# A change to a kernel

A Trainium2 kernel in raw Bass. Each change is traced through the code before it is run; then its result is given, and at the end why.

## The inputs

From the reference program:

~~~python
kernel_name = 'mk_xattn_ffn_d1_seqx_r8_2e5a33'
~~~

The reference program's inputs, by name, type and shape:

~~~text
x: float32 [32, 128, 128]
ctx_1024: float32 [32, 128, 128]
_lenS2: int32 [32]
L0_xattn_Wq: float32 [128, 128]
L0_xattn_Wk: float32 [128, 128]
L0_xattn_Wv: float32 [128, 128]
L0_xattn_Wo: float32 [128, 128]
L0_ffn_centroids: float32 [8, 128]
L0_ffn_gamma: float32 [8, 128]
L0_ffn_beta: float32 [8, 128]
L0_ffn_W1: float32 [8, 512, 128]
L0_ffn_b1: float32 [8, 512]
L0_ffn_W2: float32 [8, 128, 512]
L0_ffn_b2: float32 [8, 128]
~~~

## The kernel

This version passes the check below. Parts that the changes do not touch are left out, as marked.

~~~python
import struct
from contextlib import ExitStack
import concourse.bass as bass
from concourse import mybir
F32 = mybir.dt.float32
BF16 = mybir.dt.bfloat16
I32 = mybir.dt.int32
ALU = mybir.AluOpType
ACT = mybir.ActivationFunctionType
AX = mybir.AxisListType
def xattn_ffn_kernel(nc, x_dram, ctx_dram, lens_dram, wq_dram, wk_dram, wv_dram, wo_dram,
                     cent_dram, gamma_dram, beta_dram, w1_dram, b1_dram, w2_dram, b2_dram, out_dram):
    B, S, D = x_dram.shape
    P = 128
    H, DH = 16, D // 16
    CB = 4
    NCH = B // CB
    TOK = CB * S
# ... lines 19 to 26 left out
    QSCALE = float(DH) ** -0.5
    EPS = 1e-5
    ONE_ONE = struct.unpack("<f", struct.pack("<I", 0x3F803F80))[0]
# ... lines 30 to 35 stand in the diff
    GATE, TOKEN = 2 * D, 2 * D + 1
    NOWHERE = 1 << 20
    XT, QQ, CT, KK, VV, FT = 0, 2, 3, 5, 7, 12
# ... lines 39 to 44 stand in the diff
    assert S == P and D == P and DH == 8
    es = ExitStack()
    with es:
        def sb(name, shape, dt=F32):
            return es.enter_context(nc.sbuf_tensor(name, shape, dt))
        def psum(name, shape, dt=F32):
            return es.enter_context(nc.psum_tensor(name, shape, dt))
        def sem(name):
            return es.enter_context(nc.semaphore(name))
# ... lines 54 to 60 stand in the diff
        mask_chunk = sb("mask_chunk", [P, CB], I32)
        xn = sb("xn", [P, CB, D])
        xnT = sb("xnT", [P, TOK])
# ... lines 64 to 86 left out
        x_bias = sb("x_bias", [P, B])
        rstd = sb("rstd", [P, B])
# ... lines 89 to 94 left out
        key_id = sb("key_id", [P, 1])
# ... lines 96 to 114 left out
        f_bias = sb("f_bias", [P, CB])
        f_vare = sb("f_vare", [P, CB])
        f_rstd = sb("f_rstd", [P, CB])
        f_rz = sb("f_rz", [P, CB])
        p_tmp = sb("p_tmp", [P, CB])
        eps_t = sb("eps_t", [P, CB])
        feats = sb("feats", [P, CB, D])
        featsT = sb("featsT", [P, TOK])
        rows = [sb(f"rows{i}", [P, CB, PW]) for i in range(2)]
# ... lines 124 to 130 left out
        before = sb("before", [P, E], BF16)
        place_f = sb("place_f", [P, CB, E])
        place = [sb(f"place{i}", [P, CB], I32) for i in range(2)]
        token_f = sb("token_f", [P, CB])
        expert_id = sb("expert_id", [P, E])
        expert_base = sb("expert_base", [P, E])
# ... lines 137 to 144 stand in the diff
        tiles = sb("tiles", [P, E])
        ones_e = sb("ones_e", [P, E])
        tiles_to = sb("tiles_to", [P, E])
        tile_id = sb("tile_id", [P, NTILE])
        passed = sb("passed", [P, NTILE, E])
        tile_e = sb("tile_e", [P, NTILE, 1])
        tile_b = sb("tile_b", [P, NTILE, 1])
        tile_row = sb("tile_row", [P, NTILE], I32)
        tile_expert = sb("tile_expert", [P, NTILE], I32)
        empty = sb("empty", [P, PW])
        stack_mem = q_stack[0][:, :, :, :].rearrange("p s i t -> p (s i t)").bitcast(F32)
        tile_in = [stack_mem[:, 512 * i:512 * i + PW] for i in range(UN)]
        zT = [oT_raw[:, 0, P * i:P * (i + 1)] for i in range(4)]
        w1_now = w1_rawT
        w2_now = w2_stage[2:4]
        hidT = w2_stage
        y_sum = [oT_raw[:, 1, D * i:D * (i + 1)] for i in range(2)]
        y_out = [xn[:, i] for i in range(4)]
# ... lines 163 to 165 left out
        pj_bank = psum("pj_bank", [P, TOK])
# ... lines 167 to 170 left out
        names = ("weights_in ident_done x_in x_first lens_in ctx_in_s wt_done wt_copied const_done mask_done "
                 "stats_done ln_step ln_pow rstd_ready vare_ready ln_done xn_ready ctx_ready mchunk pj_done xT_ready ctxT_ready "
                 "q_hi k_hi q_rest_r k_rest_r q_mid k_mid q_lo k_lo keep_cols v_done v_ready scr_written "
                 "stack_in s_done max_done m_hi m_rest1 m_mid m_rest2 mp_ready mt_done mT_ready m_written m_in "
                 "st_done exp_done pv_done otraw_ready oq_done zinv_ready on_ready onT_done onT_ready "
                 "wo_done x1_done out_done0 out_done1 out_done2 out_done3 stack_init0 stack_init1 ones_init v_init pool_turn sp_turn "
# ... lines 177 to 183 stand in the diff
        CREDIT = 2
        PV_CREDIT = 4
# ... lines 186 to 191 stand in the diff
            sp.dma_start(lens_i[:, :], lens_dram.rearrange("(o b) -> o b", o=1).broadcast_to([P, B])).then_inc(s["lens_in"], 16)
            sp.dma_start(x_all[:, CB:2 * CB, :], x_dram[CB:2 * CB].rearrange("b t d -> t b d")).then_inc(s["x_first"], 16)
            for i, w in enumerate((wq_dram, wk_dram, wv_dram, wo_dram)):
                sp.dma_start(w_raw[:, i, :], w).then_inc(s["weights_in"], 16)
            def load_ctx(c):
                src = ctx_dram[bass.ds(CB * c, CB)]
                sp.dma_start(ctx_in[:, :, :], src.rearrange("b t d -> t b d")).then_inc(s["ctx_in_s"], 16)
                sp.dma_start(ctx_first[:, :, :], src[:, 0:1, :].rearrange("b o d -> o b d").broadcast_to([P, CB, D])).then_inc(s["ctx_in_s"], 16)
            load_ctx(0)
            with nc.allow_non_contiguous_dma(reason="8 x 128 values"):
                sp.dma_start(gammaT[:, :], gamma_dram.rearrange("e d -> d e")).then_inc(s["vec_in"], 16)
                sp.dma_start(betaT[:, :], beta_dram.rearrange("e d -> d e")).then_inc(s["vec_in"], 16)
            sp.dma_start(cent[:, :], cent_dram).then_inc(s["vec_in"], 16)
            sp.dma_start(b1_in[:, :], b1_dram.rearrange("e (c f) -> (e c) f", f=P)).then_inc(s["vec_in"], 16)
            for c in range(2, NCH, 2):
                sp.dma_start(x_all[:, CB * c:CB * (c + 2), :], x_dram[CB * c:CB * (c + 2)].rearrange("b t d -> t b d")).then_inc(s["x_in"], 16)
            for e in range(4):
                load_expert(sp, e)
            sp.dma_start(b2_row[:, :, :], b2_dram.rearrange("(o e) d -> o e d", o=1).broadcast_to([P, E, D])).then_inc(s["b2_in"], 16)
            def load_stack(r, half, columns):
                q_rows = q_scr.rearrange("(s i d) c t -> i (d c) s t", i=2, d=DH)
                for i in range(2):
                    sp.dma_start(q_stack[r][HROWS * i:HROWS * (i + 1), :, i, columns], q_rows[i][:, :, columns]).then_inc(s["stack_in"], 16)
                sp.dma_start(k_stack[r][0:SROWS, :, columns], k_scr.rearrange("(s i) c t -> (i c) s t", i=16)[:, :, columns]).then_inc(s["stack_in"], 16)
            def step(t, r):
                k = 2 * t + r
                known = isinstance(t, int)
                if not known or 1 <= k <= NCH:
                    if not known or k >= 3:
                        sp.wait_ge(s["st_done"], SLOTS * (k - 2))
                    sp.wait_ge(s["stack_in"], 96 * (k - 1) + 48)
                    sp.sem_inc(s["sp_turn"])
                    load_stack((r + 1) % 2, 1, slice(TOK // 2, TOK))
                if not known or k < NCH - 1:
                    sp.wait_ge(s["pj_done"], 4 * k + 3)
                    sp.sem_inc(s["sp_turn"])
                    load_ctx(k + 1)
                if not known or k < NCH:
                    if not (known and k == 0):
                        sp.wait_ge(s["stack_in"], 96 * k)
                    for scr, parts, ready, times in ((q_scr, q_parts, ("q_hi", "q_mid", "q_lo"), ((0, 1, 3), (1, 1, 2), (2, 1, 1))),
                                                     (k_scr, k_parts, ("k_hi", "k_mid", "k_lo"), ((0, 1, 1), (0, 2, 1), (0, 3, 1)))):
                        at = NT if parts is k_parts else 0
                        for name, (part, n, copies) in zip(ready, times):
                            sp.wait_ge(s[name], k + 1)
                            at = at - n if parts is k_parts else at
                            sp.dma_start(scr[:, at:at + n * copies, :], parts[:, part:part + n, :].broadcast_to([P, n * copies, TOK]) if copies > 1
                                         else parts[:, part:part + n, :]).then_inc(s["scr_written"], 16)
                            at = at + n * copies if parts is q_parts else at
                    sp.wait_ge(s["scr_written"], 96 * (k + 1))
                    if not known or k >= 2:
                        sp.wait_ge(s["st_done"], SLOTS * (k - 2) + SLOTS // 2)
                    if known and k < 2:
                        sp.wait_ge(s[f"stack_init{r}"], 1)
                    sp.sem_inc(s["sp_turn"])
# ... lines 247 to 251 left out
            with sp.Fori(2, NCH // 2 - 1) as t:
                step(t, 0)
                step(t, 1)
# ... lines 255 to 262 stand in the diff
                if not (isinstance(t, int) and t == 0):
                    sp.wait_ge(s["y_ready"], i - UN + 1)
# ... lines 265 to 271 stand in the diff
            with sp.Fori(1, NTILE // UN) as t:
                for q in range(UN):
                    load_tile(t, q)
            for q in range(4):
                sp.wait_ge(s[f"out_done{q}"], 16 * (NTILE // 4))
        @block.gpsimd
        def _(pool):
            def stack_constants(i):
                pool.memset(q_stack[i][:, :, :, :].rearrange("p a b t -> p (a b t)").bitcast(F32), 0.0).then_inc(s[f"stack_init{i}"], 1)
            def deviations(i, bs):
                pool.wait_ge(s["vare_ready"], i + 1)
                pool.tensor_tensor(rstd[:, bs], x_vare[:, bs], neg_half[:, bs], ALU.pow).then_inc(s["ln_pow"], 1)
            pool.iota(key_id[:, :], pattern=[[0, 1]], base=0, channel_multiplier=1,
                      allow_small_or_imprecise_dtypes=True).then_inc(s["const_done"], 1)
# ... lines 286 to 288 left out
            for m in (ident, ident16):
                pool.affine_select(out=m[:, :], in_=m[:, :], compare_op=ALU.not_equal, fill=1.0, base=0,
                                   pattern=[[-1, P]], channel_multiplier=1).then_inc(s["ident_done"], 1)
# ... lines 292 to 296 left out
            def constants():
# ... lines 298 to 300 left out
                pool.memset(empty[:, :], 0.0).then_inc(s["pool_turn"], 1)
# ... lines 302 to 305 left out
                for i in range(2):
                    pool.memset(rows[i][:, :, TOKEN + 1:PW], 0.0)
                pool.memset(upto[:, :], 1.0).then_inc(s["route_init"], 1)
                pool.wait_ge(s["route_init"], 1)
                pool.memset(empty[:, TOKEN:TOKEN + 1].bitcast(I32), NOWHERE).then_inc(s["route_init"], 1)
# ... lines 311 to 323 stand in the diff
                         (p_tmp, p_tmp[:, :], neg_half[:, 0:CB], ALU.pow), (f_rz, p_tmp[:, :], f_rstd[:, :], ALU.mult),
# ... lines 325 to 331 stand in the diff
                    pool.tensor_tensor(out[:, :], a, b, op).then_inc(s["pl_step"], 1)
                assert NPL == len(steps)
            def residual(c, buf):
                if not (isinstance(c, int) and c == 0):
                    pool.wait_ge(s["scattered"], 16 + 16 * CB * (c - 1))
                pool.wait_ge(s["feats_ready"], c + 1)
# ... lines 338 to 344 stand in the diff
                    pool.indirect_dma_start(out=routed, out_offset=bass.IndirectOffsetOnAxis(ap=place[buf][:, b:b + 1], axis=0),
                                            in_=rows[buf][:, b, :], in_offset=None).then_inc(s["scattered"], 16)
            def low_part(k, parts, rest, ready, lo):
                pool.wait_ge(s[ready], k + 1)
                pool.tensor_tensor(parts[:, 2, :], rest[:, :], parts[:, 1, :], ALU.subtract).then_inc(s[lo], 1)
            def keep_columns(c, buf):
                if isinstance(c, int) and c == 0:
                    pool.wait_ge(s["v_init"], 2)
                if not (isinstance(c, int) and c < 2):
                    pool.wait_ge(s["pv_done"], PV_CREDIT + SLOTS * (c - 1))
                pool.sem_inc(s["pool_turn"])
                pool.tensor_copy(v_blk[buf][:, :, :, DH:2 * DH],
                                 keep[:, bass.ds(CB * c, CB)].unsqueeze(2).unsqueeze(3).broadcast_to([P, CB, H, DH])).then_inc(s["keep_cols"], 1)
            def step(t, r):
                k = 2 * t + r
                known = isinstance(t, int)
# ... lines 361 to 374 left out
                step(k // 2, k % 2)
            with pool.Fori(2, NCH // 2) as t:
                step(t, 0)
# ... lines 378 to 387 stand in the diff
                pool.sem_inc(s["pool_turn"])
                pool.indirect_dma_start(out=out_rows, out_offset=bass.IndirectOffsetOnAxis(ap=tile_in[q][:, TOKEN:TOKEN + 1].bitcast(I32), axis=0),
                                        in_=y_out[q % 4], in_offset=None, bounds_check=T - 1, oob_is_err=False).then_inc(s[f"out_done{q % 4}"], 16)
            with pool.Fori(0, NTILE // UN) as t:
# ... lines 392 to 394 left out
        def _(act):
            act.sem_inc(s["exp_done"], CREDIT)
            act.sem_inc(s["otraw_ready"], CREDIT)
            act.wait_ge(s["wt_done"], 1)
            act.activation(wT[:, :, :].rearrange("p a b -> p (a b)"), pj_bank[:, :], ACT.Copy).then_inc(s["wt_copied"], 1)
            def expert_weights(e):
# ... lines 401 to 405 left out
                act.activation(w1_rawT[r][:, :], st_bank[:, r].rearrange("p a b -> p (a b)"), ACT.Copy).then_inc(s["w1raw_ready"], 1)
                act.wait_ge(s["w2t_done"], e + 1)
# ... lines 408 to 419 stand in the diff
                act.activation(oT_raw[:, b % 2, :], pv_bank[:, b % 2, :], ACT.Copy).then_inc(s["otraw_ready"], 1)
            def normed_out(c, b):
                act.wait_ge(s["onT_done"], 1 + CB * c + b + 1)
                act.activation(oT_norm[:, :], misc[:, 0:S], ACT.Copy).then_inc(s["onT_ready"], 1)
            def max_out(c, half):
                act.wait_ge(s["mt_done"], 2 * c + half + 1)
                if not (isinstance(c, int) and c == 0 and half == 0):
                    act.wait_ge(s["m_in"], 16 * (2 * c + half))
                act.activation(mT[:, :], mT_ps, ACT.Copy).then_inc(s["mT_ready"], 1)
# ... lines 429 to 434 left out
            def step(t, r):
                k = 2 * t + r
                known = isinstance(t, int)
                proj, vals, sc = (not known or a <= k < a + NCH for a in (0, 1, 1))
                st, tail, pick = (not known or a <= k < a + NCH for a in (2, 3, 4))
                more = not known or k < NCH - 1
                for pos in range(POS):
# ... lines 442 to 445 left out
                    if proj and pos == XT:
                        act.wait_ge(s["pj_done"], 4 * k + 1)
                        act.activation(xnT[:, :], pj_bank[:, :], ACT.Copy).then_inc(s["xT_ready"], 1)
                    if proj and pos == QQ:
                        act.wait_ge(s["pj_done"], 4 * k + 2)
                        if not (known and k == 0):
                            act.wait_ge(s["scr_written"], 96 * k)
                        act.activation(q_parts[:, 0, :], pj_bank[:, :], ACT.Copy, scale=QSCALE).then_inc(s["q_hi"], 1)
                    if proj and pos == QQ + 2:
                        act.wait_ge(s["q_rest_r"], k + 1)
                        act.activation(q_parts[:, 1, :], q_rest[:, :], ACT.Copy).then_inc(s["q_mid"], 1)
                    if vals and pos == VV:
# ... lines 458 to 462 left out
                        for b in range(CB):
                            act.activation(v_blk[(r + 1) % 2][:, b, :, 0:DH], pj_bank[:, S * b:S * (b + 1)].rearrange("p (h d) -> p h d", h=H),
                                           ACT.Copy, scale=keep[:, bass.ds(CB * (k - 1) + b, 1)]).then_inc(s["v_ready"], 1)
                    if proj and pos == CT:
                        act.wait_ge(s["pj_done"], 4 * k + 3)
                        act.activation(ctxT[r][:, :], pj_bank[:, :], ACT.Copy).then_inc(s["ctxT_ready"], 1)
                    if proj and pos == KK:
                        act.wait_ge(s["pj_done"], 4 * k + 4)
                        act.activation(k_parts[:, 0, :], pj_bank[:, :], ACT.Copy).then_inc(s["k_hi"], 1)
                    if proj and pos == KK + 2:
                        act.wait_ge(s["k_rest_r"], k + 1)
                        act.activation(k_parts[:, 1, :], k_rest[:, :], ACT.Copy).then_inc(s["k_mid"], 1)
                    if st and pos in (5, 9, 13):
                        outputs_out(k - 2, (pos - 5) // 4)
                    if tail and pos == 1:
# ... lines 478 to 480 left out
                    if tail and pos in (0, 4):
# ... lines 482 to 488 left out
                    if st and pos == 4:
                        max_rows(k - 2, 1, r)
# ... lines 491 to 513 stand in the diff
            act.activation(b1T[:, :], pj_bank[:, 64:64 + E * FC], ACT.Copy).then_inc(s["vecT_ready"], 1)
            for e in range(E_FIRST):
                expert_weights(e)
# ... lines 517 to 525 left out
            def fetch_w1(t, q):
                i = UN * t + q
                e = act.value_load(tile_expert[0:1, bass.ds(i, 1)], min_val=0, max_val=E - 1)
                if not (isinstance(t, int) and i < 2):
                    act.wait_ge(s["up_done1"], i - 1)
                act.activation(w1_now[q % 2][:, :], w1T[:, bass.ds(e, 1), :].rearrange("p o n -> p (o n)"), ACT.Copy).then_inc(s["w1_here"], 1)
            def turned_z(t, q):
                i = UN * t + q
                act.wait_ge(s["zt_done"], i + 1)
                if not (isinstance(t, int) and i < 4):
                    act.wait_ge(s["up_done1"], i - 3)
                act.activation(zT[q % 4], (misc, pj_bank)[q % 2][:, 0:P], ACT.Copy).then_inc(s["zT_ready"], 1)
            def hidden(t, q):
                i = UN * t + q
                e = act.value_load(tile_expert[0:1, bass.ds(i, 1)], min_val=0, max_val=E - 1)
                act.wait_ge(s["up_done1"], i + 1)
                if not (isinstance(t, int) and i < 2):
                    act.wait_ge(s["down_done"], i - 1)
                for c in SIDES[1]:
# ... lines 545 to 553 stand in the diff
                    if not (last and q == UN - 1):
                        fetch_w1(t if q < UN - 1 else t + 1, (q + 1) % UN)
                    hidden(t, q)
# ... lines 557 to 559 left out
            with act.Fori(1, NTILE // UN - 1) as t:
                tiles_of(t, False)
            tiles_of(NTILE // UN - 1, True)
        @block.vector
        def _(dve):
            dve.sem_inc(s["max_done"], CREDIT)
            dve.sem_inc(s["x1_done"], 1)
# ... lines 567 to 574 left out
            dve.tensor_scalar(masked_f[:, :], lens_f[:, :], key_id[:, 0:1], None, ALU.is_le).then_inc(s["mchunk"], 1)
            dve.wait_ge(s["mchunk"], 3)
            dve.tensor_tensor(tmp_a[:, :], masked_f[:, :], nonempty[:, :], ALU.mult).then_inc(s["mchunk"], 1)
            dve.wait_ge(s["mchunk"], 4)
            dve.tensor_copy(masked_i[:, :], tmp_a[:, :]).then_inc(s["mchunk"], 1)
            dve.tensor_scalar(keep[:, :], tmp_a[:, :], -1.0, 1.0, ALU.mult, ALU.add).then_inc(s["mask_done"], 1)
            def x_stats(i, lo, hi):
# ... lines 582 to 598 left out
                dve.tensor_tensor(tmp_b[:, bs], stats[:, bs, 2], stats[:, bs, 5], ALU.add).then_inc(s["ln_step"], 1)
                dve.wait_ge(s["ln_step"], n + 1)
                dve.tensor_scalar(x_neg_mean[:, bs], x_neg_mean[:, bs], -0.5, None, ALU.mult)
                dve.scalar_tensor_tensor(out=tmp_a[:, bs], in0=tmp_a[:, bs], scalar=D / 4.0, in1=tmp_a[:, bs], op0=ALU.mult,
                                         op1=ALU.mult).then_inc(s["ln_step"], 1)
                dve.wait_ge(s["ln_step"], n + 2)
                dve.tensor_tensor(tmp_b[:, bs], tmp_b[:, bs], tmp_a[:, bs], ALU.add).then_inc(s["ln_step"], 1)
                dve.wait_ge(s["ln_step"], n + 3)
                dve.tensor_scalar(x_vare[:, bs], tmp_b[:, bs], 1.0 / D, EPS, ALU.mult, ALU.add).then_inc(s["vare_ready"], 1)
# ... lines 608 to 687 left out
            def placing(c, buf, part):
                if part == 0:
                    dve.wait_ge(s["onehot_ready"], c + 1)
                    with nc.allow_low_precision(reason="counts up to 32"):
                        dve.tensor_reduce(here[:, :], onehot[:, :, :].rearrange("p b e -> p e b"), AX.X, ALU.add).then_inc(s["here_ready"], 1)
                    dve.wait_ge(s["rank_done"], c + 1)
                    dve.tensor_tensor(place_f[:, :, :], rank_ps.rearrange("p (b e) -> p b e", e=E),
                                      expert_base[:, :].unsqueeze(1).broadcast_to(wide), ALU.add).then_inc(s["rank_read"], 1)
                    dve.wait_ge(s["gate_exp"], c + 1)
                    dve.tensor_scalar(gate_e[:, :, :], gate_e[:, :, :], 1.0, None, ALU.add).then_inc(s["place_step"], 1)
                if part == 1:
                    dve.wait_ge(s["rank_read"], c + 1)
                    dve.tensor_tensor(place_f[:, :, :], place_f[:, :, :], onehot[:, :, :], ALU.mult).then_inc(s["place_step"], 1)
                    dve.wait_ge(s["here_ready"], c + 1)
                    dve.tensor_tensor(before[:, :], before[:, :], here[:, :], ALU.add).then_inc(s["before_ready"], 1)
                if part == 2:
                    if not (isinstance(c, int) and c == 0):
                        dve.wait_ge(s["scattered"], 16 + 16 * CB * (c - 1))
                    dve.wait_ge(s["place_step"], 2 * c + 2)
                    dve.reciprocal(rows[buf][:, :, GATE:GATE + 1], gate_e[:, :, :])
                    dve.tensor_copy(rows[buf][:, :, TOKEN].bitcast(I32), token_f[:, :]).then_inc(s["row_ready"], 1)
                    with nc.allow_low_precision(reason="whole numbers below 2**24, one of them not zero"):
                        dve.tensor_reduce(place[buf][:, :], place_f[:, :, :], AX.X, ALU.add).then_inc(s["place_ready"], 1)
                    dve.wait_ge(s["row_ready"], c + 1)
                    dve.tensor_scalar(token_f[:, :], token_f[:, :], float(TOK), None, ALU.add).then_inc(s["token_next"], 1)
                    dve.wait_ge(s["token_next"], c + 1)
            def weigh(c, b):
# ... lines 715 to 720 left out
                dve.tensor_tensor(o_norm[:, :, :], oq[:, :, 0:DH], z_inv[:, :, :].broadcast_to([P, H, DH]), ALU.mult).then_inc(s["on_ready"], 1)
            def add_to_x(c, b):
                dve.wait_ge(s["wo_done"], CB * c + b + 1)
                xr = x_all[:, bass.ds(CB * c + b, 1), :].rearrange("p o d -> p (o d)")
                dve.tensor_tensor(xr, misc[:, S:2 * S], xr, ALU.add).then_inc(s["x1_done"], 1)
            def step(t, r):
# ... lines 727 to 729 left out
                st, tail, pick = (not known or a <= k < a + NCH for a in (2, 3, 4))
                more = not known or k < NCH - 1
                for pos in range(POS):
                    if tail and pos in (2, 6):
# ... lines 734 to 736 left out
                    if proj and pos == QQ + 1:
# ... lines 738 to 740 left out
                        dve.scalar_tensor_tensor(out=q_rest[:, :], in0=pj_bank[:, :], scalar=QSCALE, in1=q_parts[:, 0, :],
                                                 op0=ALU.mult, op1=ALU.subtract).then_inc(s["q_rest_r"], 1)
                    if proj and pos == KK + 1:
                        dve.wait_ge(s["k_hi"], k + 1)
                        if not (known and k == 0):
                            dve.wait_ge(s["k_lo"], k)
# ... lines 747 to 754 stand in the diff
                            dve.wait_ge(s["mp_ready"], 2 * (k - 1) + pos // 8)
                        dve.tensor_reduce(neg_max[:, (pos // 4) % 2, SG * (pos % 4):SG * (pos % 4 + 1)], s_bank[:, pos % 2], AX.X, ALU.max,
                                          negate=True).then_inc(s["max_done"], 1)
                    if tail and pos == 14:
                        choose(k - 3, 0)
                    if st and pos in (7, 11, 15):
                        weigh(k - 2, (pos - 7) // 4)
                    if sc and pos % 8 == 7:
# ... lines 763 to 768 stand in the diff
                        normalise_rows(k - 3)
                    if more and pos == 13:
                        dve.wait_ge(s["pj_done"], 4 * k + 3)
# ... lines 772 to 792 left out
            def link(ins):
                n[0] += 1
                ins.then_inc(s["table_step"], 1)
# ... lines 796 to 805 stand in the diff
            link(dve.tensor_tensor_scan(tiles_to[:, :], ones_e[:, :], tiles[:, :], 0.0, ALU.mult, ALU.add))
            wide = [P, NTILE, E]
            link(dve.tensor_tensor(passed[:, :, :], tile_id[:, :].unsqueeze(2).broadcast_to(wide), tiles_to[:, :].unsqueeze(1).broadcast_to(wide), ALU.is_ge))
# ... lines 809 to 818 stand in the diff
                return dve.value_load(tile_expert[0:1, bass.ds(i, 1)], min_val=0, max_val=E - 1)
            def fetch_w2(t, q, e):
                i = UN * t + q
                if not (isinstance(t, int) and i < 2):
                    dve.wait_ge(s["down_done"], i - 1)
                dve.tensor_copy(w2_now[q % 2][:, :], w2T[:, bass.ds(e, 1), :].rearrange("p o n -> p (o n)")).then_inc(s["w2_here"], 1)
            def hidden(t, q, e):
                i = UN * t + q
                dve.wait_ge(s["up_done0"], i + 1)
                if not (isinstance(t, int) and i < 2):
                    dve.wait_ge(s["down_done"], i - 1)
                for c in SIDES[0]:
                    last = dve.tensor_scalar(hidT[q % 2][:, P * c:P * (c + 1)], s_bank[:, q % 2, c, :],
                                             b1T[:, bass.ds(FC * e + c, 1)], 0.0, ALU.add, ALU.max)
                last.then_inc(s["hidT_ready0"], 1)
            def finish(t, q, e):
                i = UN * t + q
                dve.wait_ge(s["down_done"], i + 1)
                dve.tensor_tensor(y_sum[q % 2], pv_bank[:, q % 2, 0:D], b2_row[:, bass.ds(e, 1), :].rearrange("p o n -> p (o n)"),
                                  ALU.add).then_inc(s["ysum_ready"], 1)
# ... lines 839 to 841 left out
                dve.scalar_tensor_tensor(out=y_out[q % 4], in0=y_sum[q % 2], scalar=tile_in[q][:, GATE:GATE + 1],
                                         in1=tile_in[q][:, D:2 * D], op0=ALU.mult, op1=ALU.add).then_inc(s["y_ready"], 1)
# ... lines 844 to 858 left out
        def _(pe):
            pe.sem_inc(s["pv_done"], PV_CREDIT)
            pe.sem_inc(s["oq_done"], CREDIT)
            pe.sem_inc(s["onT_done"], 1)
# ... lines 863 to 915 left out
            def step(t, r):
# ... lines 917 to 919 left out
                st, tail, pick = (not known or a <= k < a + NCH for a in (2, 3, 4))
                for pos in range(POS):
# ... lines 922 to 941 left out
                    if st and pos >= 2:
                        weighed(k - 2, (pos - 2) // 4, (pos - 2) % 4, r)
# ... lines 944 to 950 stand in the diff
                            pe.wait_ge(s["vecT_ready"], 1)
                        elif k:
                            pe.wait_ge(s["v_ready"], CB * (k - 1))
                        for b in range(CB):
                            last = pe.transpose(pj_bank[:, S * b:S * (b + 1)], xn[:, b, :], ident[:, :])
                        last.then_inc(s["pj_done"], 1)
                    if proj and pos == QQ:
                        pe.wait_ge(s["xT_ready"], k + 1)
                        pe.matmul(pj_bank[:, :], wT[:, 0, :], xnT[:, :], start=True, stop=True).then_inc(s["pj_done"], 1)
                    if vals and pos == VV:
                        if proj:
                            pe.wait_ge(s["k_rest_r"], k + 1)
                        else:
                            pe.wait_ge(s["fT_ready"], k - 3)
                        for b in range(CB):
                            last = pe.matmul(pj_bank[:, S * b:S * (b + 1)], ctxT[(r + 1) % 2][:, S * b:S * (b + 1)], wT[:, 2, :], start=True, stop=True)
                        last.then_inc(s["v_done"], 1)
                    if proj and pos == CT:
# ... lines 969 to 972 left out
                        last.then_inc(s["pj_done"], 1)
                    if proj and pos == KK:
                        pe.wait_ge(s["ctxT_ready"], k + 1)
                        pe.matmul(pj_bank[:, :], wT[:, 1, :], ctxT[r][:, :], start=True, stop=True).then_inc(s["pj_done"], 1)
                    if tail and pos == FT:
# ... lines 978 to 980 left out
                        else:
                            pe.wait_ge(s["fT_ready"], k - 3)
                        for b in range(CB):
                            last = pe.transpose(pj_bank[:, S * b:S * (b + 1)], feats[:, b, :], ident[:, :])
                        last.then_inc(s["fT_done"], 1)
# ... lines 986 to 1112 left out
~~~

## The check

Each version is built for the chip and then run in the instruction-level simulator with its race detector on. The run must end, and the outputs must be finite and agree with the reference within bounds. A version can fail by a data race, a semaphore race, a deadlock, NaN or inf, wrong values, a read of memory that it has not written, or a refusal by the build. The simulator fills memory that was never written with NaN and refuses most reads of bytes that still belong to an earlier tile.

## Change 1, to the kernel above

~~~diff
--- before.py
+++ after.py
@@ -30,6 +30,7 @@
     E, F, _ = w1_dram.shape
     FC = F // P
     T = B * S
+    ROOM = T + P
     UN = 8
     NTILE = -(-(T // P + E - 1) // UN) * UN
     PW = 2 * D + 4
@@ -39,6 +40,8 @@
     E_FIRST = 2
     PREPARE = (1, 3, 6, 8, 11, 13)
     SIDES = (range(FC // 2), range(FC // 2, FC))
+    XN_AT = {6: (0, 1), 8: (2,), 10: (3,)}
+    Z_AT = {12: (0,), 14: (1, 2), 15: (3,)}
     NPL = 7
     POS = SLOTS
     STEPS = NCH + 4
@@ -54,7 +57,7 @@
         q_scr = nc.dram_tensor("q_scr", (P, NT, TOK), BF16, kind="Internal").ap()
         k_scr = nc.dram_tensor("k_scr", (P, NT, TOK), BF16, kind="Internal").ap()
         m_scr = nc.dram_tensor("m_scr", (96, S), BF16, kind="Internal").ap()
-        routed = nc.dram_tensor("routed", (E * T + P, PW), F32, kind="Internal").ap()
+        routed = nc.dram_tensor("routed", (E * ROOM + P, PW), F32, kind="Internal").ap()
         x_all = sb("x_all", [P, B, D])
         ctx_in = sb("ctx_in", [P, CB, D])
         ctx_first = sb("ctx_first", [P, CB, D])
@@ -137,8 +140,6 @@
         upto = sb("upto", [P, P], BF16)
         ones16 = sb("ones16", [P, P], BF16)
         count = sb("count", [P, E])
-        c_tmp = sb("c_tmp", [P, E])
-        c_over = sb("c_over", [P, E])
         pad_place = sb("pad_place", [P, E], I32)
         tile_bound = sb("tile_bound", [P, T // P])
         has_tile = sb("has_tile", [P, E, T // P])
@@ -177,7 +178,7 @@
                  "vec_in b2_in w_in0 w_in1 w_in2 w_in3 w1t_done w2t_done w1raw_ready w2T_ready beta_done w1T_ready b1_ready "
                  "route_init stat_step stats_ready route_vars pl_step feats_ready z_ready residual_ready best_ready choice_step here_ready before_ready rank_read fT_done fT_ready score_done "
                  "gate_exp place_step place_ready onehot_ready rank_done row_ready score_read vec_turn moments_read token_next scattered vec_turned vecT_ready "
-                 "count_done table_step pad_ready padded table_ready tile_in0 tile_in1 tile_in2 tile_in3 tile_in4 tile_in5 tile_in6 tile_in7 empty_in "
+                 "count_done table_step pad_ready padded0 padded1 table_ready tile_in0 tile_in1 tile_in2 tile_in3 tile_in4 tile_in5 tile_in6 tile_in7 empty_in "
                  "zt_done zT_ready up_done0 up_done1 w1_here w2_here hidT_ready0 hidT_ready1 down_done ysum_ready y_ready").split()
         s = {n: sem(n) for n in names}
         block = es.enter_context(nc.Block())
@@ -186,6 +187,11 @@
         def load_expert(engine, e):
             engine.dma_start(w1_stage[e % 4][:, :, :], w1_dram[e].rearrange("(c f) d -> f c d", f=P)).then_inc(s[f"w_in{e % 4}"], 16)
             engine.dma_start(w2_stage[e % 4][:, :], w2_dram[e]).then_inc(s[f"w_in{e % 4}"], 16)
+        def pad(engine, i):
+            engine.wait_ge(s["pad_ready"], 1)
+            for e in range(i * E // 2, (i + 1) * E // 2):
+                row = engine.value_load(pad_place[0:1, e:e + 1], min_val=0, max_val=E * ROOM - P)
+                engine.dma_start(routed[bass.ds(row, P), :], empty[:, :]).then_inc(s[f"padded{i}"], 16)
         @block.sync
         def _(sp):
             sp.dma_start(x_all[:, 0:CB, :], x_dram[0:CB].rearrange("b t d -> t b d")).then_inc(s["x_first"], 16)
@@ -255,8 +261,10 @@
             step(NCH // 2 - 1, 0)
             step(NCH // 2 - 1, 1)
             step(NCH // 2, 0)
+            pad(sp, 0)
             sp.wait_ge(s["scattered"], 16 * (B + 1))
-            sp.wait_ge(s["padded"], 16 * E)
+            for i in range(2):
+                sp.wait_ge(s[f"padded{i}"], 16 * E // 2)
             sp.wait_ge(s["table_ready"], 1)
             def load_tile(t, q):
                 i = UN * t + q
@@ -265,7 +273,7 @@
                     sp.sem_inc(s["sp_turn"])
                     sp.wait_ge(s[f"out_done{q % 4}"], 16 * (2 * t + q // 4 - 1))
                     sp.sem_inc(s["sp_turn"])
-                row = sp.value_load(tile_row[0:1, bass.ds(i, 1)], min_val=0, max_val=E * T)
+                row = sp.value_load(tile_row[0:1, bass.ds(i, 1)], min_val=0, max_val=E * ROOM)
                 sp.dma_start(tile_in[q], routed[bass.ds(row, P), :]).then_inc(s[f"tile_in{q}"], 16)
             for q in range(UN):
                 load_tile(0, q)
@@ -311,13 +319,13 @@
                 pool.affine_select(out=upto[:, :], in_=upto[:, :], compare_op=ALU.is_gt, fill=0.0, base=0,
                                    pattern=[[1, P]], channel_multiplier=-1)
                 pool.iota(expert_id[:, :], pattern=[[1, E]], base=0, channel_multiplier=0, allow_small_or_imprecise_dtypes=True)
-                pool.iota(expert_base[:, :], pattern=[[T, E]], base=0, channel_multiplier=0, allow_small_or_imprecise_dtypes=True)
+                pool.iota(expert_base[:, :], pattern=[[ROOM, E]], base=0, channel_multiplier=0, allow_small_or_imprecise_dtypes=True)
                 pool.iota(tile_bound[:, :], pattern=[[P, T // P]], base=0, channel_multiplier=0, allow_small_or_imprecise_dtypes=True)
                 pool.iota(tile_id[:, :], pattern=[[1, NTILE]], base=0, channel_multiplier=0, allow_small_or_imprecise_dtypes=True)
                 pool.iota(token_f[:, :], pattern=[[S, CB]], base=0, channel_multiplier=1,
                           allow_small_or_imprecise_dtypes=True).then_inc(s["route_init"], 1)
                 pool.wait_ge(s["route_init"], 3)
-                pool.dma_start(routed[E * T:E * T + P, :], empty[:, :]).then_inc(s["scattered"], 16)
+                pool.dma_start(routed[E * ROOM:E * ROOM + P, :], empty[:, :]).then_inc(s["scattered"], 16)
             def route_vars(c):
                 steps = ((f_rstd, f_vare[:, :], neg_half[:, 0:CB], ALU.pow), (p_tmp, f_rstd[:, :], f_rstd[:, :], ALU.mult),
                          (p_tmp, p_tmp[:, :], f_mv[:, :, 1], ALU.mult), (p_tmp, p_tmp[:, :], eps_t[:, :], ALU.add),
@@ -325,7 +333,7 @@
                          (f_bias, f_rz[:, :], f_neg_mean[:, :], ALU.mult))
                 pool.wait_ge(s["route_vars"], c + 1)
                 if not (isinstance(c, int) and c == 0):
-                    pool.wait_ge(s["z_ready"], c)
+                    pool.wait_ge(s["z_ready"], CB * c)
                 for i, (out, a, b, op) in enumerate(steps):
                     if i:
                         pool.wait_ge(s["pl_step"], NPL * c + i)
@@ -338,7 +346,7 @@
                 pool.tensor_tensor(rows[buf][:, :, D:2 * D], feats[:, :, :], x_all[:, bass.ds(CB * c, CB), :], ALU.add).then_inc(s["residual_ready"], 1)
             def scatter(c, buf):
                 pool.wait_ge(s["residual_ready"], c + 1)
-                pool.wait_ge(s["z_ready"], c + 1)
+                pool.wait_ge(s["z_ready"], CB * (c + 1))
                 pool.wait_ge(s["place_ready"], c + 1)
                 pool.sem_inc(s["pool_turn"])
                 for b in range(CB):
@@ -378,10 +386,6 @@
                 step(t, 1)
             for k in range(NCH, STEPS):
                 step(k // 2, k % 2)
-            pool.wait_ge(s["pad_ready"], 1)
-            for e in range(E):
-                pool.indirect_dma_start(out=routed, out_offset=bass.IndirectOffsetOnAxis(ap=pad_place[:, e:e + 1], axis=0),
-                                        in_=empty[:, :], in_offset=None, bounds_check=E * T - 1, oob_is_err=False).then_inc(s["padded"], 16)
             out_rows = out_dram.rearrange("b t d -> (b t) d")
             def store(t, q):
                 pool.wait_ge(s["y_ready"], UN * t + q + 1)
@@ -408,12 +412,11 @@
                 act.activation(w2T[:, e, :], pv_bank[:, r, :], ACT.Copy).then_inc(s["w2T_ready"], 1)
                 if e + 4 < E:
                     load_expert(act, e + 4)
-            def normalise(c):
+            def normalise(c, batches):
                 act.wait_ge(s["ln_done"], (1 if isinstance(c, int) and c < 2 else 2))
-                for b in range(CB):
-                    last = act.activation(xn[:, b, :], x_all[:, bass.ds(CB * c + b, 1), :].rearrange("p o d -> p (o d)"), ACT.Identity,
-                                          bias=x_bias[:, bass.ds(CB * c + b, 1)], scale=rstd[:, bass.ds(CB * c + b, 1)])
-                last.then_inc(s["xn_ready"], 1)
+                for b in batches:
+                    act.activation(xn[:, b, :], x_all[:, bass.ds(CB * c + b, 1), :].rearrange("p o d -> p (o d)"), ACT.Identity,
+                                   bias=x_bias[:, bass.ds(CB * c + b, 1)], scale=rstd[:, bass.ds(CB * c + b, 1)]).then_inc(s["xn_ready"], 1)
             def outputs_out(c, b):
                 act.wait_ge(s["pv_done"], PV_CREDIT + SLOTS * c + 4 * b + 4)
                 act.wait_ge(s["oq_done"], CB * c + b + 1)
@@ -491,23 +494,25 @@
                     if pick and pos == 3:
                         act.wait_ge(s["best_ready"], k - 3)
                         act.activation(gate_e[:, :, :], best[:, :, :], ACT.Exp, scale=-1.0).then_inc(s["gate_exp"], 1)
-                    if tail and pos == 11:
+                    if tail and pos == FT:
+                        act.wait_ge(s["fT_done"], k - 2)
+                        act.activation(featsT[:, :], pj_bank[:, :], ACT.Copy).then_inc(s["fT_ready"], 1)
+                    if tail and pos in Z_AT:
                         act.wait_ge(s["pl_step"], NPL * (k - 2))
                         if not (known and k == 3):
                             act.wait_ge(s["scattered"], 16 + 16 * CB * (k - 4))
-                        for b in range(CB):
-                            last = act.activation(rows[(r + 1) % 2][:, b, 0:D], x_all[:, bass.ds(CB * (k - 3) + b, 1), :].rearrange("p o d -> p (o d)"),
-                                                  ACT.Identity, bias=f_bias[:, b:b + 1], scale=f_rz[:, b:b + 1])
-                        last.then_inc(s["z_ready"], 1)
-                    if tail and pos == FT:
-                        act.wait_ge(s["fT_done"], k - 2)
-                        act.activation(featsT[:, :], pj_bank[:, :], ACT.Copy).then_inc(s["fT_ready"], 1)
-                    if more and pos == 14:
+                        for b in Z_AT[pos]:
+                            act.activation(rows[(r + 1) % 2][:, b, 0:D], x_all[:, bass.ds(CB * (k - 3) + b, 1), :].rearrange("p o d -> p (o d)"),
+                                           ACT.Identity, bias=f_bias[:, b:b + 1], scale=f_rz[:, b:b + 1]).then_inc(s["z_ready"], 1)
+                    if more and pos in XN_AT and not (known and k == 1):
                         act.wait_ge(s["pj_done"], 4 * k + 1)
-                        normalise(k + 1)
+                        normalise(k + 1, XN_AT[pos])
+                    if known and k == 1 and pos == 14:
+                        act.wait_ge(s["pj_done"], 4 * k + 1)
+                        normalise(k + 1, range(CB))
                     if known and k == 1 and pos in PREPARE:
                         expert_weights(PREPARE.index(pos) + E_FIRST)
-            normalise(0)
+            normalise(0, range(CB))
             step(0, 0)
             act.wait_ge(s["vec_turned"], 1)
             act.activation(centT[:, :], pj_bank[:, 0:E], ACT.Copy)
@@ -545,9 +550,10 @@
                     last = act.activation(hidT[q % 2][:, P * c:P * (c + 1)], st_bank[:, q % 2, c, :], ACT.Relu,
                                           bias=b1T[:, bass.ds(FC * e + c, 1)])
                 last.then_inc(s["hidT_ready1"], 1)
+            pad(act, 1)
             act.wait_ge(s["table_ready"], 1)
+            fetch_w1(0, 0)
             turned_z(0, 0)
-            fetch_w1(0, 0)
             turned_z(0, 1)
             def tiles_of(t, last):
                 for q in range(UN):
@@ -747,8 +753,8 @@
                         dve.tensor_tensor(k_rest[:, :], pj_bank[:, :], k_parts[:, 0, :], ALU.subtract).then_inc(s["k_rest_r"], 1)
                     if pick and pos < 4:
                         choose(k - 4, pos + 1)
-                    if pick and 7 <= pos <= 9:
-                        placing(k - 4, r, pos - 7)
+                    if pick and pos in (7, 9):
+                        placing(k - 4, r, (pos - 5) // 2)
                     if sc:
                         dve.wait_ge(s["s_done"], SLOTS * (k - 1) + pos + 1)
                         if pos % 8 == 0 and not (known and k == 1 and pos == 0):
@@ -763,6 +769,8 @@
                         max_parts(k - 1, pos // 8, known)
                     if tail and pos == 3:
                         weigh(k - 3, 3)
+                    if pick and pos == 6:
+                        placing(k - 4, r, 0)
                     if tail and pos == 6:
                         row_stats(k - 3)
                     if tail and pos == 10:
@@ -796,10 +804,7 @@
                 dve.wait_ge(s["table_step"], n[0])
             dve.wait_ge(s["count_done"], 1)
             link(dve.tensor_copy(count[:, :], pj_bank[:, 0:E]))
-            link(dve.tensor_scalar(c_tmp[:, :], count[:, :], key_id[:, 0:1], None, ALU.add))
-            link(dve.tensor_scalar(c_over[:, :], c_tmp[:, :], float(T), float(NOWHERE), ALU.is_ge, ALU.mult))
-            link(dve.tensor_tensor(c_tmp[:, :], c_tmp[:, :], expert_base[:, :], ALU.add))
-            dve.tensor_tensor(pad_place[:, :], c_tmp[:, :], c_over[:, :], ALU.add).then_inc(s["pad_ready"], 1)
+            dve.tensor_tensor(pad_place[:, :], count[:, :], expert_base[:, :], ALU.add).then_inc(s["pad_ready"], 1)
             link(dve.tensor_tensor(has_tile[:, :, :], count[:, :].unsqueeze(2).broadcast_to([P, E, T // P]),
                                    tile_bound[:, :].unsqueeze(1).broadcast_to([P, E, T // P]), ALU.is_gt))
             link(dve.tensor_reduce(tiles[:, :], has_tile[:, :, :], AX.X, ALU.add))
@@ -809,10 +814,10 @@
             link(dve.tensor_reduce(tile_e[:, :, 0], passed[:, :, :], AX.X, ALU.add))
             link(dve.tensor_tensor(passed[:, :, :], passed[:, :, :], tiles[:, :].unsqueeze(1).broadcast_to(wide), ALU.mult))
             link(dve.tensor_reduce(tile_b[:, :, 0], passed[:, :, :], AX.X, ALU.add))
-            link(dve.scalar_tensor_tensor(out=tile_b[:, :, 0], in0=tile_e[:, :, 0], scalar=float(T // P), in1=tile_b[:, :, 0], op0=ALU.mult, op1=ALU.subtract))
+            link(dve.scalar_tensor_tensor(out=tile_b[:, :, 0], in0=tile_e[:, :, 0], scalar=float(ROOM // P), in1=tile_b[:, :, 0], op0=ALU.mult, op1=ALU.subtract))
             link(dve.tensor_tensor(tile_b[:, :, 0], tile_b[:, :, 0], tile_id[:, :], ALU.add))
             dve.tensor_scalar(tile_expert[:, :], tile_e[:, :, 0], float(E - 1), None, ALU.min)
-            dve.tensor_scalar(tile_row[:, :], tile_b[:, :, 0], float(P), float(E * T), ALU.mult, ALU.min).then_inc(s["table_ready"], 1)
+            dve.tensor_scalar(tile_row[:, :], tile_b[:, :, 0], float(P), float(E * ROOM), ALU.mult, ALU.min).then_inc(s["table_ready"], 1)
             dve.wait_ge(s["table_ready"], 1)
             dve.wait_ge(s["b2_in"], 16)
             def expert_of(i):
@@ -944,7 +949,7 @@
                     if tail and pos < 2:
                         weighed(k - 3, 3, 2 + pos, (r + 1) % 2)
                     if proj and pos == XT:
-                        pe.wait_ge(s["xn_ready"], k + 1)
+                        pe.wait_ge(s["xn_ready"], CB * (k + 1))
                         if not known or k >= 4:
                             pe.wait_ge(s["fT_ready"], k - 3)
                         elif k == 1:
~~~

### Trace

1. The diff, in order.
   - `ROOM = T + P` is new; `routed` grows to `E * ROOM + P` rows.
   - `XN_AT` and `Z_AT` are position tables.
   - `c_tmp` and `c_over` go. `padded` becomes `padded0` and `padded1`.
   - `pad(engine, i)` is new: `value_load` of `pad_place`, then a plain DMA from `empty` into `routed`.
   - SP calls `pad(sp, 0)` and waits on both padded semaphores; the `tile_row` bound changes.
   - `expert_base` steps by ROOM; the initial empty block moves to row `E * ROOM`.
   - `route_vars` and `scatter` count `z_ready` by CB. Pool's indirect pads go.
   - `normalise` takes batches and increments `xn_ready` per batch, at positions 6, 8, 10 (14 at k = 1).
   - The z activations move from position 11 to 12, 14, 15, after the FT copy.
   - ACT gets `pad(act, 1)`, and `fetch_w1(0, 0)` moves ahead of `turned_z(0, 0)`.
   - On DVE, `placing` parts 0, 1, 2 go from positions 7, 8, 9 to 6 (after the max), 7, 9.
   - The table arithmetic uses ROOM; PE waits `xn_ready` at `CB * (k + 1)`.

2. Geometry of `routed`. Numbers for illustration: B = 32 and E = 8 give T = 4096, ROOM = 4224, E*ROOM = 33792. Region e holds ranks 0..count-1 from row 4224e. The pad covers `[4224e + count, +128)`. With count = 4096 it ends at 4224(e+1), exactly the region end; with count = 0 it covers rows 0..127. No pad touches a data row or another region. The largest start is 7*4224 + 4096 = 33664 = E*ROOM - P, which is the stated `max_val`. In bounds.

3. Tiles. `tile_b = tile_e * (ROOM // P) - tiles before + tile_id`, then times P. For expert 2 with 5 tiles before it and id 6: 2*33 - 5 + 6 = 67, row 8576 = 2*4224 + 128, its second tile. Past the last tile, `tile_e` = E, so the value is at least E*ROOM and is clamped to E*ROOM, the initialised empty block. A partial last tile ends less than 128 rows past count, inside the pad. Everything read was written. ROOM is a multiple of P, so the factor 33 is exact.

4. Does `pad_place` partition 0 hold the right value? Formerly `key_id` was added per partition; now `count + expert_base` is the start and the DMA covers P rows. `expert_base` has `channel_multiplier=0`, and the old code added `key_id` to a count used as the same number on each partition. Values stay below 2^24. `link(count)` is waited before the add, and `pad_ready` rides on the add. `n[0]` counts only linked instructions, so dropping three leaves the printed chain consistent.

5. Who wrote `empty` before SP and ACT read it? Pool's two memsets precede the initial DMA: the second increments `route_init`, and Pool waits 3 there. DVE's `placing` part 2 waits `scattered` for c >= 1, for example 16 at c = 1, so the initial DMA itself lies behind `pad_ready`. The edge exists through DVE's later `pad_ready`. Nobody writes `empty` afterwards in the printed lines.

6. Padded counts: `range(i*E//2, (i+1)*E//2)` is 0..3 and 4..7, four DMAs of 16 each; `16 * E // 2` = 64. SP waits for the full sum of each, a case where a shared DMA semaphore is sound: the Trainium skill's DMA page says only the full count means the data landed. Each semaphore has one issuing engine. SP also waits `scattered` at 16*(B+1), so tile reads follow every write.

7. Are pads and the last scatters a race? Pads wait only `pad_ready`, which follows `count_done`, while Pool's last scatter may still be in flight, now on another engine's queue. By step 2 the rows are disjoint, so no byte is shared. Formerly both were Pool DMAs, and the Trainium skill says a shared queue orders no completion, so the passing form was not ordered by that either. A detector that charges an indirect write with the whole tensor would object; that is not shown and remains a risk.

8. Deadlock from the pads? SP's next instruction already waited for all scatters; ACT's next waited `table_ready`, which DVE issues after `pad_ready`. DVE's route to `pad_ready` needs `count_done` from PE, and ACT's post-pad instructions are tile work. No new cycle is visible.

9. `z_ready`. ACT emits 1 + 2 + 1 = 4 per chunk. `route_vars(c)` waits 4c: all readers of `f_bias` and `f_rz` of chunk c-1 are finished. `scatter(c)` waits 4(c+1). Chunk 0: 4; chunk 1: 8; last: 4*NCH. One in-order engine emits these, so the values are unambiguous. Buffer `rows[(r+1)%2]` at k = 5 (c = 2) waits `16 + 16*CB*1` = 80, the initial DMA plus chunk 0's four scatters, the last user of that buffer.
   Could the later z block Pool in a cycle? `scatter(c)` also needs `place_ready`, set at DVE position 9 of step c+4, already after position 15 of step c+3. `route_vars(c)` follows DVE's step c+3 statistics, and needs z of ACT step c+2. No circle.
   Does anyone overwrite `x_all` chunk k-3 meanwhile? `add_to_x` on it must precede its statistics. Closed.

10. `xn_ready`. `normalise(0, range(CB))` gives 4; step 0 adds 2+1+1 = 8 in all; step 1 adds four at position 14 = 12; a middle step k brings it to 4(k+2). PE at step k waits 4(k+1), as required, and `more` stops at NCH-2, giving 4*NCH. WAR on `xn`: each batch waits `pj_done` 4k+1, the transposes of `xn` in step k, already waited by ACT at XT. `normalise(1)` at step 0 position 6 still waits `ln_done` 1, the same edge as before; `normalise(2)` stays at position 14, where `ln_done` 2 is first asked for. The statistics lines behind `ln_done` are left out.

11. `placing` part 0 earlier. It waits `onehot_ready`, `rank_done` and `gate_exp`. `gate_exp` comes from ACT position 3, and `choose` ends at DVE position 3. PE's rank matmul is in left-out lines. Question: can DVE stall PE before that matmul? Part 0 stands after the position 6 `max_done`, so with two credits PE can run through positions 7 and 8 of the scores. A rank matmul at PE position 8 or before is reachable; its exact position is not printed. Formerly part 0 at 7 stood before position 7's max, which also left exactly the same number of `max_done` increments (through 6). So this reduce gives PE no fewer credits than before. However, `max_parts` at position 7 is later in both forms, while `row_stats` at 6 is now after part 0. `row_stats` feeds Pool's route and then ACT at 12; the rank matmul would depend on that only through later positions. Position 7's `weigh(k - 2, 0)` was after part 0 before as well. Nearly the same prefix, so this closes but for `row_stats`.

12. Data order of `placing`: `place_f` is rewritten in part 0 after the previous chunk's reduce on the same engine; part 1 waits `rank_read` and `here_ready`; part 2 waits `place_step` 2c+2. `(7-5)//2` = 1 and `(9-5)//2` = 2. Each part runs once, in order. `before` is still updated only after `rank_done`.

13. `fetch_w1(0, 0)` before `turned_z(0, 0)`: it writes `w1_rawT[0]`, whose last preparation reads on PE belong to the k = 1 weights. `table_ready` follows `count_done` on PE, long after. `tile_expert` is behind the same `table_ready` wait.

14. Weighing. No definite fault stands. The remaining risks are the detector's view of step 7, left-out waits on `z_ready` or `xn_ready`, and PE's rank position. The riskiest new access is the pad DMA beside in-flight scatters, closed by `ROOM = T + P` with disjoint rows and by SP's waits on `scattered`, `padded0` and `padded1`. The forecast is that the version passes.

Verdict before the run: it passes the check (chance of passing: 82 in 100).

### Result

The version passed the check.

## Why change 1 passed

A near version failed with a semaphore race:

~~~text
SemaphoreRace: SP (I-321) waits for semaphore $212 padded >= 16, which can be met by Pool (I-1116) (incremented it to 16) and also by Pool (I-1137) (incremented it to 128): on hardware the wait may pass after either.
~~~

From that version to this one (the hunks that bear on the fault; 5 others are left out):

~~~diff
--- before.py
+++ after.py
@@ -31,4 +31,5 @@
     FC = F // P
     T = B * S
+    ROOM = T + P
     UN = 8
     NTILE = -(-(T // P + E - 1) // UN) * UN
@@ -154,5 +153,4 @@
         tile_row = sb("tile_row", [P, NTILE], I32)
         tile_expert = sb("tile_expert", [P, NTILE], I32)
-        tile_pads = sb("tile_pads", [P, NTILE], I32)
         empty = sb("empty", [P, PW])
         stack_mem = q_stack[0][:, :, :, :].rearrange("p s i t -> p (s i t)").bitcast(F32)
@@ -181,5 +179,5 @@
                  "route_init stat_step stats_ready route_vars pl_step feats_ready z_ready residual_ready best_ready choice_step here_ready before_ready rank_read fT_done fT_ready score_done "
                  "gate_exp place_step place_ready onehot_ready rank_done row_ready score_read vec_turn moments_read token_next scattered vec_turned vecT_ready "
-                 "count_done table_step pad_ready padded table_ready tile_in0 tile_in1 tile_in2 tile_in3 tile_in4 tile_in5 tile_in6 tile_in7 empty_in "
+                 "count_done table_step pad_ready padded0 padded1 table_ready tile_in0 tile_in1 tile_in2 tile_in3 tile_in4 tile_in5 tile_in6 tile_in7 empty_in "
                  "zt_done zT_ready up_done0 up_done1 w1_here w2_here hidT_ready0 hidT_ready1 down_done ysum_ready y_ready").split()
         s = {n: sem(n) for n in names}
@@ -190,4 +188,9 @@
             engine.dma_start(w1_stage[e % 4][:, :, :], w1_dram[e].rearrange("(c f) d -> f c d", f=P)).then_inc(s[f"w_in{e % 4}"], 16)
             engine.dma_start(w2_stage[e % 4][:, :], w2_dram[e]).then_inc(s[f"w_in{e % 4}"], 16)
+        def pad(engine, i):
+            engine.wait_ge(s["pad_ready"], 1)
+            for e in range(i * E // 2, (i + 1) * E // 2):
+                row = engine.value_load(pad_place[0:1, e:e + 1], min_val=0, max_val=E * ROOM - P)
+                engine.dma_start(routed[bass.ds(row, P), :], empty[:, :]).then_inc(s[f"padded{i}"], 16)
         @block.sync
         def _(sp):
@@ -259,5 +262,8 @@
             step(NCH // 2 - 1, 1)
             step(NCH // 2, 0)
+            pad(sp, 0)
             sp.wait_ge(s["scattered"], 16 * (B + 1))
+            for i in range(2):
+                sp.wait_ge(s[f"padded{i}"], 16 * E // 2)
             sp.wait_ge(s["table_ready"], 1)
             def load_tile(t, q):
@@ -268,12 +274,8 @@
                     sp.wait_ge(s[f"out_done{q % 4}"], 16 * (2 * t + q // 4 - 1))
                     sp.sem_inc(s["sp_turn"])
-                if isinstance(t, int) and t == 0:
-                    sp.wait_ge(s["padded"], sp.value_load(tile_pads[0:1, i:i + 1], min_val=16, max_val=16 * E))
-                    sp.sem_inc(s["sp_turn"])
-                row = sp.value_load(tile_row[0:1, bass.ds(i, 1)], min_val=0, max_val=E * T)
+                row = sp.value_load(tile_row[0:1, bass.ds(i, 1)], min_val=0, max_val=E * ROOM)
                 sp.dma_start(tile_in[q], routed[bass.ds(row, P), :]).then_inc(s[f"tile_in{q}"], 16)
             for q in range(UN):
                 load_tile(0, q)
-            sp.wait_ge(s["padded"], 16 * E)
             with sp.Fori(1, NTILE // UN) as t:
                 for q in range(UN):
@@ -385,8 +387,4 @@
             for k in range(NCH, STEPS):
                 step(k // 2, k % 2)
-            pool.wait_ge(s["pad_ready"], 1)
-            for e in range(E):
-                pool.indirect_dma_start(out=routed, out_offset=bass.IndirectOffsetOnAxis(ap=pad_place[:, e:e + 1], axis=0),
-                                        in_=empty[:, :], in_offset=None, bounds_check=E * T - 1, oob_is_err=False).then_inc(s["padded"], 16)
             out_rows = out_dram.rearrange("b t d -> (b t) d")
             def store(t, q):
@@ -553,7 +551,8 @@
                                           bias=b1T[:, bass.ds(FC * e + c, 1)])
                 last.then_inc(s["hidT_ready1"], 1)
+            pad(act, 1)
             act.wait_ge(s["table_ready"], 1)
+            fetch_w1(0, 0)
             turned_z(0, 0)
-            fetch_w1(0, 0)
             turned_z(0, 1)
             def tiles_of(t, last):
@@ -819,10 +815,8 @@
             link(dve.tensor_tensor(passed[:, :, :], passed[:, :, :], tiles[:, :].unsqueeze(1).broadcast_to(wide), ALU.mult))
             link(dve.tensor_reduce(tile_b[:, :, 0], passed[:, :, :], AX.X, ALU.add))
-            link(dve.scalar_tensor_tensor(out=tile_b[:, :, 0], in0=tile_e[:, :, 0], scalar=float(T // P), in1=tile_b[:, :, 0], op0=ALU.mult, op1=ALU.subtract))
+            link(dve.scalar_tensor_tensor(out=tile_b[:, :, 0], in0=tile_e[:, :, 0], scalar=float(ROOM // P), in1=tile_b[:, :, 0], op0=ALU.mult, op1=ALU.subtract))
             link(dve.tensor_tensor(tile_b[:, :, 0], tile_b[:, :, 0], tile_id[:, :], ALU.add))
             dve.tensor_scalar(tile_expert[:, :], tile_e[:, :, 0], float(E - 1), None, ALU.min)
-            link(dve.tensor_scalar(tile_e[:, :, 0], tile_e[:, :, 0], float(E - 1), 1.0, ALU.min, ALU.add))
-            dve.tensor_scalar(tile_pads[:, :], tile_e[:, :, 0], 16.0, None, ALU.mult)
-            dve.tensor_scalar(tile_row[:, :], tile_b[:, :, 0], float(P), float(E * T), ALU.mult, ALU.min).then_inc(s["table_ready"], 1)
+            dve.tensor_scalar(tile_row[:, :], tile_b[:, :, 0], float(P), float(E * ROOM), ALU.mult, ALU.min).then_inc(s["table_ready"], 1)
             dve.wait_ge(s["table_ready"], 1)
             dve.wait_ge(s["b2_in"], 16)
~~~

The place most likely to break is SP's permission to read padded tiles of `routed`. The near version let SP go on at partial counts: `sp.wait_ge(s["padded"], sp.value_load(tile_pads[0:1, i:i + 1], min_val=16, max_val=16 * E))`, while Pool put E pad DMAs on the one semaphore `padded`. The message shows it: SP waits `padded >= 16`, which Pool (I-1116), reaching 16, can meet, and so can Pool (I-1137), reaching 128 = 16 * 8. The value 16 therefore does not name the first pad.

The rule comes from the message and from the Trainium skill's DMA page: with DMAs in flight sharing a semaphore and nothing ordering their increments, an intermediate value does not say whose bytes landed, and only the full count does.

Here no partial wait on the pad semaphores remains; the partial waits on `scattered`, such as `16 + 16 * CB * (c - 1)`, are kept from the passing kernel, and the check did not refuse them. `pad(sp, 0)` and `pad(act, 1)` give each semaphore one issuing engine and four DMAs, and SP waits `16 * E // 2` = 64 on each before any `load_tile`. Full waits are needed here because a partial count does not say whose pad landed, and every expert's pad may lie in a tile.

Issuing pads beside possibly unfinished scatters is safe because `ROOM = T + P`: region e's pad starts at its count, at most T, so it ends within the region and meets no data row. SP's wait `16 * (B + 1)` on `scattered` covers the scatters before tile reads.

On a chip. No chip run of this version is shown, and a pass in the simulator leaves that open.

The trace in hindsight. The forecast was right. Step 6 decided it, with the disjoint rows of step 2. The recount agrees: largest pad start 7*4224 + 4096 = 33664, four pads of 16 = 64 per semaphore, `z_ready` 4 per chunk, `xn_ready` 4(k+2), `scattered` 80 at k = 5. The message's 128 confirms the assumed E = 8. In the simulator the result settles step 7's doubt over pads beside indirect scatters, and step 11's doubt over the unprinted rank matmul position and the later `row_stats`. Steps 10, 11 and 13 rested in part on left-out lines.

To carry over. When several DMAs in flight increment one semaphore, check that every wait on it asks for the full sum of those issued, or that each increment it does not count is ordered after the wait or after the increments it counts. When padding writes move to another engine, check also that their rows cannot meet data rows still being scattered.
